# A change to a kernel

A Trainium2 kernel in raw Bass for eight cores. Each change is traced through the code before it is run; then its result is given, and at the end why.

## The inputs

From the reference program:

~~~python
kernel_name = 'mk_vit_tower_d4_tok_img256_r4_aff801'
~~~

The reference program's inputs, by name, type and shape, before any split over the cores:

~~~text
x: float32 [8, 64, 128, 64]
L0_tok_W: float32 [64, 1152]
L0_attn_Wq: float32 [64, 64]
L0_attn_bq: float32 [64]
L0_attn_Wk: float32 [64, 64]
L0_attn_bk: float32 [64]
L0_attn_Wv: float32 [64, 64]
L0_attn_bv: float32 [64]
L0_attn_Wo: float32 [64, 64]
L0_attn_bo: float32 [64]
L0_attn_shift_logits: float32 [4, 4]
L0_attn_alibi_slope: float32 [4]
L0_ffn_router_w: float32 [8, 64]
L0_ffn_w1: float32 [8, 64, 64]
L0_ffn_b1: float32 [8, 64]
L0_ffn_w2: float32 [8, 64, 64]
L0_ffn_b2: float32 [8, 64]
L1_attn_Wq: float32 [64, 64]
L1_attn_Wk: float32 [64, 64]
L1_attn_Wv: float32 [64, 64]
L1_attn_Wm: float32 [64, 64]
L1_attn_W1: float32 [128, 128]
L1_attn_W2: float32 [128, 64]
L1_attn_g1: float32 [64]
L1_attn_b1: float32 [64]
L1_attn_g2: float32 [64]
L1_attn_b2: float32 [64]
L1_ffn_Wg: float32 [8, 64]
L1_ffn_bg: float32 [8]
L1_ffn_W1: float32 [8, 256, 64]
L1_ffn_b1: float32 [8, 256]
L1_ffn_W2: float32 [8, 64, 256]
L1_ffn_b2: float32 [8, 64]
L2_attn_Wq: float32 [64, 64]
L2_attn_Wk: float32 [64, 64]
L2_ffn_Wg: float32 [64, 8]
L2_ffn_bg: float32 [8]
L2_ffn_W1: float32 [8, 64, 256]
L2_ffn_b1: float32 [8, 256]
L2_ffn_W2: float32 [8, 256, 64]
L2_ffn_b2: float32 [8, 64]
L3_attn_Wk: float32 [64, 64]
L3_attn_Wv: float32 [64, 64]
L3_attn_Wr: float32 [64, 64]
L3_attn_Wo: float32 [64, 64]
L3_attn_Wk_ffn: float32 [64, 256]
L3_attn_Wv_ffn: float32 [256, 64]
L3_attn_Wr_ffn: float32 [64, 64]
L3_attn_g1: float32 [64]
L3_attn_b1: float32 [64]
L3_attn_g2: float32 [64]
L3_attn_b2: float32 [64]
L3_attn_spatial_decay: float32 [64]
L3_attn_spatial_first: float32 [64]
L3_ffn_W1: float32 [64, 256]
L3_ffn_b1: float32 [256]
L3_ffn_Wg: float32 [256, 8]
L3_ffn_bg: float32 [8]
L3_ffn_Wd: float32 [8, 256, 64]
L3_ffn_bd: float32 [8, 64]
~~~

## The kernel

This version passes the check below. Parts that the changes do not touch are left out, as marked.

~~~python
# ... lines 1 to 3 stand in the diff
from contextlib import ExitStack
F32 = mybir.dt.float32
U32 = mybir.dt.uint32
FR = mybir.dt.float32r
ALU = mybir.AluOpType
ACT = mybir.ActivationFunctionType
AX = mybir.AxisListType.X
B = 1
CORES = 8
# ... lines 13 to 17 left out
L = V * NP
TT = L // 128
HALF = L // 2
# ... lines 21 to 25 left out
SHIFTS = (0, 4, 8, 12)
SMAX = SHIFTS[-1]
WINDOW = 64
QB = 32
NQ = L // QB
KW = QB + WINDOW
SW = KW + SMAX
LP = SMAX + L + WINDOW
# ... lines 34 to 39 stand in the diff
              ("svals", 4), ("pen", SW), ("selq", QB), ("keep", KW), ("keept", QB), ("left", SMAX),
              ("right", WINDOW), ("slope_row", 1), ("pos_row", 128)],
    "moe0": [("w1", E * C), ("w2", 4 * C), ("wr", E), ("b1", 4), ("b2", C), ("pick", 4 * 128), ("fold", C)],
    "attn1": [("wq", C), ("wkv", 2 * C), ("wm", C), ("w1x", 128), ("w1m", 128), ("w2", C), ("g1", 1), ("b1", 1),
              ("g2", C), ("b2", C), ("head", C)],
    "moe1": [("w1", E * HID), ("w2", 16 * C), ("wr", E), ("b1", 16), ("b2", 4), ("br", TT * E)],
    "attn2": [("wq", 128), ("wk", C)],
    "moe2": [("w1", E * HID), ("w2", 16 * C), ("wr", E), ("b1", 16), ("b2", 4), ("br", TT * E)],
    "attn3": [("wk", 128), ("wv", 128), ("wr", 128), ("wo", C), ("wkf", HID), ("wvf", 2 * C), ("wrf", C),
# ... lines 49 to 51 left out
def columns(image):
    at, out = 0, {}
# ... lines 54 to 57 left out
class Memory:
    def __init__(self, nc, ctx):
        self.nc, self.ctx, self.open = nc, ctx, []
        self.stored = nc.alloc_semaphore("stored")
        self.loaded = {n: nc.alloc_semaphore(f"loaded_{n}") for n in (*IMAGES, "ident", "iota", "pos")}
        self.h = self.sb("h", [128, B, TT, C])
        self.ident = self.sb("ident", [128, 128])
        self.halves = self.sb("halves", [128, TT])
        self.eps = self.sb("eps", [128, TT])
        self.carrier = self.sb("carrier", [128, 1])
        self.spare, self.tables = self.sb("spare", [128, 32]), 0
        self.eps_squared = self.sb("eps_squared", [128, 1])
        self.zeros = self.sb("zeros", [128, 256])
        self.iota = self.sb("iota", [128, TT, E])
        self.pos = self.sb("pos", [1, L])
        self.xn = self.sb("xn", [128, TT, C])
        self.xc = self.sb("xc", [128, TT, C])
        self.pick = self.sb("pick", [128, 4 * 128], FR)
        self.bs = self.sb("bs", [128, TT, 6])
        self.mv = self.sb("mv", [128, TT, 2])
        self.ve = self.sb("ve", [128, TT])
        self.rs = self.sb("rs", [128, TT])
        self.images = {n: self.sb(f"img_{n}", [128, columns(n)[1]]) for n in IMAGES}
        self.pairs = [ctx.enter_context(nc.psum_tensor(f"banks{k}", [128, 1024], F32)) for k in range(4)]
# ... lines 82 to 87 stand in the diff
    return t[:, r::2]
def of_half(t, g):
    return t[:, 4 * g:4 * g + 4]
def layernorm_vector(nc, dve, mem, m, sems, wait_source=None):
    normalise(nc, dve, mem, lambda g: of_half(mem.h[:, 0], g), lambda g: of_half(mem.xn, g), m, sems, wait_source)
def normalise(nc, dve, mem, source, out, m, sems, wait_source=None, part=of_half, doubled=False):
    steps = sems["ln_steps"]
    for g in range(2):
        if wait_source:
            wait_source(g)
        bs, mv, at = part(mem.bs, g), part(mem.mv, g), 6 * m + 3 * g
        for k in range(TT // 2):
            ins = nc.vector.bn_stats(bs[:, k, :], source(g)[:, k])
        ins.then_inc(steps, 1)
        dve.wait_ge(steps, at + 1)
        for k in range(TT // 2):
            ins = nc.vector.bn_aggr(mv[:, k, :], bs[:, k, :])
        ins.then_inc(steps, 1)
        dve.wait_ge(steps, at + 2)
        nc.vector.tensor_tensor(part(mem.xc, g), source(g), per_tile(mv[:, :, 0]), ALU.subtract).then_inc(steps, 1)
    for g in range(2):
        dve.wait_ge(sems["std_ready"], 2 * m + g + 1)
        nc.vector.reciprocal(part(mem.rs, g), part(mem.ve, g)).then_inc(sems["rstd_ready"], 1)
        dve.wait_ge(steps, 6 * m + 3 * g + 3)
        dve.wait_ge(sems["rstd_ready"], 2 * m + g + 1)
        centred, scale = part(mem.xc, g), per_tile(part(mem.rs, g))
        if doubled:
            centred = centred.unsqueeze(2).to_broadcast([128, TT // 2, 2, C])
            scale = part(mem.rs, g).unsqueeze(2).unsqueeze(3).to_broadcast([128, TT // 2, 2, C])
        nc.vector.tensor_tensor(out(g), centred, scale, ALU.mult).then_inc(sems["xn_ready"], 1)
def layernorm_scalar(nc, act, mem, m, sems, part=of_half, scale=1.0, eps=None):
    table_of(nc, mem, ACT.Sqrt)
    for g in range(2):
        act.wait_ge(sems["ln_steps"], 6 * m + 3 * g + 2)
        nc.scalar.activation(part(mem.ve, g), part(mem.mv, g)[:, :, 1], ACT.Sqrt, scale=scale,
                             bias=mem.eps[:, 0:1] if eps is None else eps).then_inc(sems["std_ready"], 1)
# ... lines 124 to 129 left out
def fill(nc, mem, bank, n):
    for _ in range(n):
        nc.tensor.matmul(bank[:, 0:256], mem.zeros[:, 0:128], mem.zeros[:], start=True, stop=True)
def open_sems(nc, mem, stage, names):
    sems = {n: nc.alloc_semaphore(f"{stage}_{n}") for n in names}
    mem.open.extend(sems.values())
    return sems
def close_sems(nc, mem):
    nc.clear_and_free_semaphores(mem.open)
    nc.all_engine_barrier()
    mem.open = []
def input_ready(dve, before):
    def wait(g):
        if before:
            signal, *counts = before.kept
            dve.wait_ge(signal, counts[g])
    return wait
class Stage:
    def __init__(self, kept, pool, vector, scalar, tensor, sync=None):
        self.kept = kept
        self.pool, self.vector, self.scalar, self.tensor, self.sync = pool, vector, scalar, tensor, sync
def weights_of(mem, stage):
    return lambda name, rows=slice(0, 128): image_part(mem, stage, name, rows)
def stage_tok(nc, mem, ctx, x, images):
    sb = lambda n, s: ctx.enter_context(nc.sbuf_tensor(n, s, F32))
# ... lines 155 to 157 left out
    S = open_sems(nc, mem, "tok", ("x_first", "x_second", "edge", "zeroed", "fold_psum", "folded",
                                   "tokens_psum", "tokens_ready", "turned", "kept"))
# ... lines 160 to 165 left out
    def load(sp, name):
        sp.dma_start(mem.images[name][:], images[name]).then_inc(mem.loaded[name], 16)
# ... lines 168 to 175 left out
    def on_sync(sp):
        load(sp, "tok")
        load_x(sp, 0, (0, 5))
        load_x(sp, 0, (5, 9))
        load_x(sp, 0, (9, 13))
        load_x(sp, 0, (13, 16))
        load_edge(sp, 0)
        sp.dma_start(mem.ident[:], images["ident"]).then_inc(mem.loaded["ident"], 16)
        load(sp, "attn0")
        sp.dma_start(mem.pos[:], images["pos"]).then_inc(mem.loaded["pos"], 16)
        load(sp, "moe0")
# ... lines 187 to 192 stand in the diff
        nc.gpsimd.memset(mem.eps[:], EPS)
        nc.gpsimd.memset(mem.eps_squared[:], EPS * EPS).then_inc(S["zeroed"], 1)
        attn0_zero(nc, pool, mem)
        pool.wait_ge(mem.loaded["moe0"], 16)
        nc.gpsimd.tensor_copy(mem.pick[:], image_part(mem, "moe0", "pick"))
    def on_vector(dve):
        dve.wait_ge(S["fold_psum"], 2)
        to, part = fold_part(1)
# ... lines 201 to 204 left out
        for s in range(2):
            nc.vector.tensor_copy(h[:, s], turned[:, 256 * s:256 * s + 256].rearrange("p (r q c) -> p r q c", r=2, q=2)
                                  ).then_inc(S["kept"], 1)
    def on_scalar(act):
# ... lines 209 to 214 left out
        to, part = fold_part(0)
# ... lines 216 to 222 left out
    def on_tensor(pe):
        pe.wait_ge(mem.loaded["tok"], 16)
# ... lines 225 to 246 left out
        pe.wait_ge(mem.loaded["ident"], 16)
        for s in range(2):
            pe.wait_ge(S["tokens_ready"], s + 1)
            for r in range(2):
                at = 256 * s + 128 * r
                last = nc.tensor.transpose(turned[:, at:at + 128], tokens[:, at:at + 128], mem.ident[:])
        last.then_inc(S["turned"], 1)
    return Stage((S["kept"], 1, 2), on_pool, on_vector, on_scalar, on_tensor, on_sync)
def image_part(mem, stage, name, rows=slice(0, 128)):
    at, n = columns(stage)[0][name]
# ... lines 257 to 275 left out
class Gate:
    def __init__(self, sb, top2):
        self.top2 = top2
        self.lg = sb("lg", [128, TT, E])
        self.m8 = sb("m8", [128, TT, 8])
        self.i8 = sb("i8", [128, TT, 8], U32)
        self.dif = sb("dif", [128, TT])
        self.ex = sb("ex", [128, TT, E])
        self.wtop = sb("wtop", [128, 2, TT])
        self.hot = sb("hot", [128, 2, TT, E])
        self.cw = sb("cw", [128, TT, E])
        self.parts = sb("cw_parts", [128, TT, 2, E], FR) if top2 else None
def gate_vector(nc, dve, mem, S, gate, scores, bias, whole=False):
    lg, m8, i8, dif, ex, wtop, hot, cw = gate.lg, gate.m8, gate.i8, gate.dif, gate.ex, gate.wtop, gate.hot, gate.cw
    k = [0]
    def step(ins):
        k[0] += 1
        ins.then_inc(S["gate"], 1)
# ... lines 294 to 311 left out
    if gate.top2:
        nc.vector.tensor_tensor(dif[:], m8[:, :, 0], m8[:, :, 1], ALU.subtract).then_inc(S["picked"], 1)
# ... lines 314 to 323 left out
        ins = nc.vector.tensor_tensor(cw[:], hot[:, 0], hot[:, 1], ALU.add)
# ... lines 325 to 333 left out
    else:
        own()
        nc.vector.tensor_tensor(lg[:], lg[:], per_tile(m8[:, :, 0], E), ALU.subtract).then_inc(S["picked"], 1)
# ... lines 337 to 381 left out
def stage_moe0(nc, mem, ctx, stage, before):
    PAIRS = E // 2
    sb = lambda n, s, d=F32: ctx.enter_context(nc.sbuf_tensor(f"{stage}_{n}", s, d))
# ... lines 385 to 391 left out
    S = open_sems(nc, mem, stage, LN_SEMS + XT_SEMS + GATE_SEMS + (
        "hidden", "hid_ready", "cwt_zeroed", "cwt_psum", "cwt_ready", "spread_psum", "weighed", "ot_psum", "ot_ready", "out_psum",
        "h_plus_xn", "kept"))
# ... lines 395 to 397 left out
    def on_pool(pool):
# ... lines 399 to 401 left out
    def on_vector(dve):
        dve.wait_ge(mem.loaded["iota"], 16)
# ... lines 404 to 413 left out
        for g in range(2):
            half = of_half(mem.h[:, 0], g)
            nc.vector.tensor_tensor(half, half, OUT[:, 256 * g:256 * g + 256].rearrange("p (t c) -> p t c", c=C), ALU.add
                                    ).then_inc(S["kept"], 1)
    def on_scalar(act):
        layernorm_scalar(nc, act, mem, 0, S)
        table_of(nc, mem, ACT.Gelu)
        act.wait_ge(mem.loaded[stage], 16)
# ... lines 422 to 430 left out
    def on_tensor(pe):
        pe.wait_ge(mem.loaded[stage], 16)
# ... lines 433 to 461 left out
    return Stage((S["kept"], 1, 2), on_pool, on_vector, on_scalar, on_tensor)
def stage_moe_wide(nc, mem, ctx, stage, before):
# ... lines 464 to 470 stand in the diff
    hid = sb("hid", [128, RING, L])
    ys = sb("ys", [128, 2, L])
    prod = sb("prod", [128, 2, TT, 2, C])
    gate = Gate(sb, True)
    S = open_sems(nc, mem, stage, LN_SEMS + XT_SEMS + GATE_SEMS + (
        "hidden", "hid_ready", "half_experts", "experts", "ys_ready", "y_turned", "weighed", "added", "summed", "kept"))
# ... lines 477 to 480 left out
    def cols(r):
        return slice(512 * r, 512 * r + 512)
    def tokens_of(p, part):
        return prod[:, p % 2, :, part].rearrange("p (r k) c -> p r k c", r=2)
    h_by_parity = mem.h[:, 0].rearrange("p (k r) c -> p r k c", r=2)
    def on_pool(pool):
        for p in range(LAST):
            pool.wait_ge(S["weighed"], p + 1)
            for part in range(2):
                if 2 * p + part:
# ... lines 491 to 497 stand in the diff
                    whole=True)
        dve.wait_ge(S["weights_ready"], 1)
        def weigh(p, tiles):
            nc.vector.tensor_tensor(prod[:, p % 2, tiles], YT.rearrange("p (j e c) -> p j e c", e=2, c=C)[:, tiles],
# ... lines 502 to 509 left out
        for r in range(2):
            dve.wait_ge(S["y_turned"], LAST + 1 + r)
            weigh(LAST, slice(4 * r, 4 * r + 4))
# ... lines 513 to 515 left out
            dve.wait_ge(S["summed"], r + 1)
            nc.vector.tensor_tensor(half, half, tokens_of(LAST, 1)[:, r], ALU.add).then_inc(S["kept"], 1)
# ... lines 518 to 524 stand in the diff
                u = (n - RING) // 2
                act.wait_ge(S["half_experts" if u % 2 == 0 else "experts"], u // 2 + 1)
# ... lines 527 to 530 left out
        def keep_outputs(p, at):
            act.wait_ge(S["experts"], p + 1 + (at.start > 0))
            nc.scalar.activation(ys[:, p % 2, at], Y[:, at], ACT.Identity, bias=b2[:, p:p + 1]).then_inc(S["ys_ready"], 1)
# ... lines 534 to 537 left out
        for u in range(1, UNITS):
# ... lines 539 to 541 left out
            if u % 2 and u < UNITS - 1:
# ... lines 543 to 545 left out
                keep_outputs(p, slice(0, L))
        act.wait_ge(S["y_turned"], LAST - 1)
# ... lines 548 to 554 stand in the diff
        def hidden(n):
            if n >= 2:
                pe.wait_ge(S["hid_ready"], n - 1)
            first_layer(nc, pe, w("w1"), xt, chunk_of(n), HB[n % 2]).then_inc(S["hidden"], 1)
        def half_unit(u, r):
            p, part = u // 2, u % 2
            for e in range(2):
                at = C * (4 * p + 2 * e + part)
                last = nc.tensor.matmul(Y[C * e:C * e + C, cols(r)], w2[:, at:at + C], hid[:, (2 * u + e) % RING, cols(r)],
# ... lines 564 to 573 left out
        def turn_outputs(p, r):
            for k in range(TT // 2):
                at = 512 * r + 128 * k
# ... lines 577 to 595 left out
        first, second = UNITS - 2, UNITS - 1
# ... lines 597 to 601 left out
        half_unit(first, 0)
        half_unit(second, 0).then_inc(S["experts"], 1)
        half_unit(first, 1)
# ... lines 605 to 607 left out
        half_unit(second, 1).then_inc(S["experts"], 1)
# ... lines 609 to 616 stand in the diff
    hid = sb("hid", [128, 2, L])
    cwt = sb("cwt", [TT * E, 128])
    prod = sb("prod", [128, 2, 512])
# ... lines 620 to 622 left out
    S = open_sems(nc, mem, stage, LN_SEMS + XT_SEMS + GATE_SEMS + (
        "hidden", "hid_ready", "experts", "weighed", "summed", "parted", "folding", "folded", "cwt_psum", "cwt_ready", "bias_psum", "h_plus_bias", "kept"))
# ... lines 625 to 628 left out
    def on_pool(pool):
        for n, j in enumerate(BY_SCALAR):
# ... lines 631 to 633 left out
            pool.wait_ge(S["folding"], 2 * n + 1)
# ... lines 635 to 642 stand in the diff
        def add_bias():
# ... lines 644 to 659 left out
        def keep(r):
# ... lines 661 to 664 left out
            nc.vector.tensor_tensor(half, half, res[:, 4 * r:4 * r + 4], ALU.add).then_inc(S["kept"], 1)
# ... lines 666 to 678 left out
        keep(1)
# ... lines 680 to 686 stand in the diff
            for c in range(2):
# ... lines 688 to 693 left out
        for n, j in enumerate(BY_SCALAR):
# ... lines 695 to 697 left out
            for e in range(E):
# ... lines 699 to 706 stand in the diff
        for c in range(2):
            first_layer(nc, pe, w("w1"), xt, c, HB[c]).then_inc(S["hidden"], 1)
        def score():
            fill(nc, mem, CT, 2)
# ... lines 711 to 735 left out
        pe.wait_ge(S["cwt_ready"], 1)
# ... lines 737 to 747 stand in the diff
    ks = sb("ks", [128, HALF])
    top = sb("top", [128, TT])
# ... lines 750 to 753 left out
    part = sb("part", [128, 2, 128])
    S = open_sems(nc, mem, stage, LN_SEMS + XT_SEMS + (
        "projected", "q_even", "q_odd", "k_ready", "scored", "topped", "exped", "p_turned", "pt_ready", "mixed",
        "part_ready", "gathered", "recip", "added"))
    TQ = mem.bank[0:2]
    SC = mem.pairs[1:3]
    PT = mem.bank[6:8]
# ... lines 761 to 764 left out
    def on_pool(pool):
        pass
    def on_vector(dve):
# ... lines 768 to 770 left out
        nc.vector.tensor_scalar(qs[:, cols(1)], TQ[1], C ** -0.5, None, ALU.mult).then_inc(S["q_odd"], 1)
        def maximum(u):
            dve.wait_ge(S["scored"], u + 1)
            nc.vector.tensor_reduce(top[:, u:u + 1], SC[u % 2][:], AX, ALU.max, negate=True).then_inc(S["topped"], 1)
        def copy_pt(u):
            dve.wait_ge(S["p_turned"], 2 * u + 2)
            nc.vector.tensor_copy(pt[:, u % 2, cols(1)], PT[1]).then_inc(S["pt_ready"], 1)
# ... lines 778 to 790 left out
    def on_scalar(act):
# ... lines 792 to 797 left out
        nc.scalar.activation(qs[:, cols(0)], TQ[0], ACT.Copy, scale=C ** -0.5).then_inc(S["q_even"], 1)
# ... lines 799 to 804 left out
        def copy_pt(u):
            act.wait_ge(S["p_turned"], 2 * u + 1)
            nc.scalar.activation(pt[:, u % 2, cols(0)], PT[0], ACT.Copy).then_inc(S["pt_ready"], 1)
        def copy_part(u):
# ... lines 809 to 811 left out
            nc.scalar.activation(part[:, u % 2], TQ[u % 2][:, 0:128], ACT.Copy).then_inc(S["part_ready"], 1)
        for u in range(TT + 2):
# ... lines 814 to 816 left out
                exponentials(u)
# ... lines 818 to 825 stand in the diff
            last = nc.tensor.matmul(KB[rows_of(r)], w("wk")[rows_of(r)], xt[rows_of(r)], start=True, stop=True)
        last.then_inc(S["projected"], 1)
        for r in range(2):
            nc.tensor.matmul(TQ[r], w("wq")[rows_of(r)], xt[rows_of(r)], start=True, stop=True
                             ).then_inc(S["projected"], 1)
        pe.wait_ge(S["k_ready"], 1)
        def score(u):
# ... lines 833 to 836 left out
            at = 512 * (u % 2) + 128 * (u // 2)
            for half in range(2):
                rows = rows_of(half)
                last = nc.tensor.matmul(SC[u % 2][:, cols(half)], qs[rows, at:at + 128], ks[rows], start=True, stop=True)
            last.then_inc(S["scored"], 1)
        def turn(u):
# ... lines 843 to 845 left out
            for half in range(2):
                for c in range(4):
                    at = 512 * half + 128 * c
# ... lines 849 to 864 left out
        for u in range(TT + 3):
# ... lines 866 to 873 left out
            if u > TT:
# ... lines 875 to 881 stand in the diff
    ke, kr, kf = (sb(n, [128, 2, TT // 2, C]) for n in ("ke", "kr", "kf"))
    vs = sb("vs", [128, 2, TT // 2, C + 1])
    kvm = sb("kvm", [128, C + H1])
    den, num = sb("den", [128, 2, TT // 2, H1]), sb("num", [128, TT, C])
    msgt = sb("msgt", [128, HALF])
    mg = sb("mg", [128, TT, C])
    mt, up = sb("mt", [128, HALF]), sb("up", [128, L])
    mn = sb("mn", [128, TT, C])
    S = open_sems(nc, mem, stage, LN_SEMS + XT_SEMS + (
        "ones", "relu", "q_psum", "q_parts", "q_feat", "kv_psum", "k_parts", "k_feat", "v_ready", "kv_sum", "kvm_ready",
        "num_psum", "den_ready", "den_inverse", "num_ready", "msg_turned", "msgt_ready", "merged", "mg_turned",
        "mt_ready", "up", "up_ready", "down", "scaled", "h_plus_xn", "h_plus_bias", "kept"))
    T = mem.bank[0:2]
    Q = mem.bank[2]
    UP = mem.bank[2:4]
# ... lines 897 to 899 left out
    def cols(r):
        return slice(512 * r, 512 * r + 512)
    def four(bank, width):
# ... lines 903 to 909 stand in the diff
        pool.wait_ge(S["h_plus_xn"], 1)
# ... lines 911 to 917 stand in the diff
            dve.wait_ge(S["k_parts"], r + 1)
# ... lines 919 to 930 left out
        for r in range(2):
# ... lines 932 to 935 left out
            nc.vector.reciprocal(den[:, r], den[:, r]).then_inc(S["den_inverse"], 1)
# ... lines 937 to 941 left out
        normalise(nc, dve, mem, lambda r: four(MO[r], C), lambda r: of_parity(mg, r), 1, S,
                  lambda r: dve.wait_ge(S["merged"], 1), of_parity)
# ... lines 944 to 946 left out
        normalise(nc, dve, mem, lambda r: four(MO[r], C), lambda r: of_parity(mn, r), 2, S,
                  lambda r: dve.wait_ge(S["down"], r + 1), of_parity)
        dve.wait_ge(S["h_plus_bias"], 1)
        for r in range(2):
            part = of_parity(mn, r)
# ... lines 952 to 955 left out
        for g in range(2):
            h = of_half(mem.h[:, 0], g)
            nc.vector.tensor_tensor(h, h, of_half(mn, g), ALU.add).then_inc(S["kept"], 1)
# ... lines 959 to 965 stand in the diff
            nc.scalar.activation(ke[:, r], four(KV[r], 2 * C)[:, :, 0:C], ACT.Exp).then_inc(S["k_parts"], 1)
# ... lines 967 to 975 left out
        layernorm_scalar(nc, act, mem, 1, S, of_parity)
# ... lines 977 to 979 left out
        for r in range(2):
            act.wait_ge(S["up"], r + 1)
            nc.scalar.activation(up[:, cols(r)], UP[r], ACT.Relu).then_inc(S["up_ready"], 1)
        layernorm_scalar(nc, act, mem, 2, S, of_parity)
# ... lines 984 to 990 stand in the diff
        for k in range(TT // 2):
# ... lines 992 to 1037 left out
        for r in range(2):
            nc.tensor.matmul(UP[r], w("w1m")[rows_of(r)], mt[rows_of(r)], start=False, stop=True).then_inc(S["up"], 1)
# ... lines 1040 to 1046 left out
    return Stage((S["kept"], 1, 2), on_pool, on_vector, on_scalar, on_tensor)
class Attn0:
    def __init__(self, mem, ctx):
        sb = lambda n, s, d=F32: ctx.enter_context(mem.nc.sbuf_tensor(f"attn0_{n}", s, d))
        self.xp = sb("xp", [128, SMAX + L])
        self.xs = sb("xs", [C + 1, L + WINDOW])
        self.bq = sb("bq", [128, 1])
        self.nslope = sb("nslope", [128, 1])
        self.setup = sb("setup", [128, 4, 4])
        self.smax, self.ssum, self.srec = sb("smax", [128, 1]), sb("ssum", [128, 1]), sb("srec", [128, 1])
        self.ws = sb("ws", [128, 4])
        self.ratio = sb("ratio", [128, 4])
        self.wrec = sb("wrec", [128, 1])
        self.pen = sb("pen", [128, SW], FR)
        self.ident = sb("ident", [128, 128], FR)
        self.qd = sb("qd", [128, NQ, H0, QB])
        self.kt = sb("kt", [128, LP])
        self.vw = sb("vw", [KW, NQ, C + 1])
        self.ctx_t = sb("ctx_t", [C + 1, L])
        self.cn = sb("cn", [128, 2, 4, C])
        self.zeroed, self.steps, self.exped = (mem.nc.alloc_semaphore(f"early_{n}") for n in ("zeroed", "steps", "setup_exp"))
def attn0_zero(nc, pool, mem):
# ... lines 1069 to 1077 left out
    for n, first in enumerate(SHIFTS):
        last = SHIFTS[n + 1] if n < 3 else L
        pool.wait_ge(zeroed, 6 + n)
        nc.gpsimd.memset(own.xs[C:C + 1, first:last], n + 1.0).then_inc(zeroed, 1)
    for n, (part, block_at) in enumerate(((64, NQ - 2), (32, NQ - 1), (64, NQ - 1))):
# ... lines 1083 to 1085 left out
def attn0_setup_vector(nc, dve, mem):
# ... lines 1087 to 1089 left out
    dve.wait_ge(mem.loaded["attn0"], 16)
# ... lines 1091 to 1108 left out
    dve.wait_ge(mem.loaded["ident"], 16)
# ... lines 1110 to 1119 left out
def stage_attn0(nc, mem, ctx, stage, before):
    sb = lambda n, s, d=F32: ctx.enter_context(nc.sbuf_tensor(f"{stage}_{n}", s, d))
# ... lines 1122 to 1128 left out
    top = sb("top", [128, 2, 4])
# ... lines 1130 to 1134 left out
    S = open_sems(nc, mem, stage, LN_SEMS + (
        "turned", "xp_even", "xp_odd", "near_ready", "far_ready", "xs_near", "xs_far", "q_psum", "k_psum", "q_first", "q_second", "k_first",
        "k_second", "v_psum", "v_scalar", "v_vector", "scored", "topped", "exped", "mixing", "mixed", "in_window",
        "p_turned", "pt_ready", "pt_masked", "valued", "rec_ready", "sel_ready", "cn_ready", "cn_second", "ctx_psum", "ctx_ready",
        "out_psum", "added"))
# ... lines 1140 to 1158 left out
    def on_pool(pool):
# ... lines 1160 to 1179 left out
    def on_vector(dve):
# ... lines 1181 to 1192 left out
        def queries(part):
            dve.wait_ge(S["q_psum"], 2)
            for hd in range(H0):
                rows = head_rows(hd)
# ... lines 1197 to 1203 left out
        def mix(n):
# ... lines 1205 to 1207 left out
            for k in range(1, 4):
                at = SMAX - SHIFTS[k]
# ... lines 1210 to 1247 left out
        for hd in range(H0 // 2, H0):
            rows, cols = head_rows(hd), slice(DH0 * hd, DH0 * hd + DH0)
# ... lines 1250 to 1256 left out
    def on_scalar(act):
# ... lines 1258 to 1265 left out
        for part in range(2):
            for hd in range(H0):
                rows = head_rows(hd)
# ... lines 1269 to 1271 left out
        def values(m):
            to, part = value_part(m)
            act.wait_ge(S["v_psum"], m + 1)
            nc.scalar.activation(to, part, ACT.Copy).then_inc(S["v_scalar"], 1)
        def exponentials(n):
# ... lines 1277 to 1279 left out
            for k in range(4):
                nc.scalar.activation(e[:, n % 2, k, :], SB[n % 2][:, SW * k:SW * k + SW], ACT.Exp,
                                     bias=top[:, n % 2, k:k + 1]).then_inc(S["exped"], 1)
# ... lines 1283 to 1287 left out
        def own_heads(n):
# ... lines 1289 to 1291 left out
            for hd in range(H0 if n < LAST else H0 // 2):
                rows, cols = head_rows(hd), slice(DH0 * hd, DH0 * hd + DH0)
# ... lines 1294 to 1315 left out
    def on_tensor(pe):
        pe.wait_ge(mem.loaded[stage], 16)
        pe.wait_ge(mem.loaded["pos"], 16)
        for half in range(2):
# ... lines 1320 to 1322 left out
        for half in range(2):
# ... lines 1324 to 1332 left out
        for half in range(2):
# ... lines 1334 to 1338 left out
        def values(m):
            for b in range(8 * m, 8 * m + 8):
                last = nc.tensor.matmul(VB[m][0:KW, C * (b % 8):C * (b % 8) + C], xs[:, QB * b:QB * b + KW],
                                        w("wv", slice(0, C + 1)), start=True, stop=True)
            last.then_inc(S["v_psum"], 1)
# ... lines 1344 to 1379 left out
        def gather(n):
# ... lines 1381 to 1384 left out
            for k in range(4):
                at = 128 * (n % 4) + QB * k
# ... lines 1387 to 1427 left out
        fill(nc, mem, SB[0], 2)
        gather(LAST)
        fill(nc, mem, SB[0], 2)
        pe.wait_ge(S["ctx_ready"], 2)
        for u in range(TT):
            at = 512 * (u % 2) + 128 * (u // 2)
            last = nc.tensor.matmul(SB[0][:, C * u:C * u + C], ctx_t[:, at:at + 128], w("wo", slice(0, C + 1)),
                                    start=True, stop=True)
        last.then_inc(S["out_psum"], 1)
# ... lines 1437 to 1443 stand in the diff
    ht = sb("ht", [128, HALF])
    wu, wrow = sb("wu", [128, 2]), sb("wrow", [128, HALF])
    o, p, q = (sb(n, [128, HALF + 1]) for n in ("o", "p", "q"))
    a1, e1, a2, e2, top, ev, num, den, sr = (
        sb(n, [128, HALF]) for n in ("a1", "e1", "a2", "e2", "top", "ev", "num", "den", "sr"))
    sy = sb("sy", [128, HALF])
    h2 = sb("h2", [128, HALF])
    relu, kk = sb("relu", [128, 4, HALF]), sb("kk", [128, 2, L])
    th, gated = sb("th", [128, 2, TT // 2, C]), sb("gated", [128, TT, C])
    S = open_sems(nc, mem, stage, LN_SEMS + (
        "consts", "x0_var", "x0_rstd", "x0_ready", "turned", "ht_ready", "kvr", "wkv", "logs", "exps", "sr_ready",
        "sy_ready", "x1_psum", "x1_ready", "turned2", "h2_ready", "up", "relu_ready", "kk_ready", "gate_psum",
        "th_ready", "down", "h_plus_x1", "gated", "kept"))
    ZT = mem.bank[0:2]
    K, VALUE, R = mem.bank[2:5]
# ... lines 1459 to 1462 left out
    UP = mem.bank[4:8]
    def in_halves(t, half, r):
        return t[C * half:C * half + C].rearrange("c (v m two) -> c two m v", m=8, two=2)[:, r]
    def bank_half(bank, half, rows):
        return bank_mv(bank[rows])[:, :, V // 2 * half:V // 2 * (half + 1)]
    def by_tile(bank):
        return bank.rearrange("p (t c) -> p t c", c=C)
    def on_pool(pool):
# ... lines 1471 to 1474 left out
        nc.gpsimd.tensor_tensor(rs0[:], ve0[:], mem.halves[:], ALU.pow).then_inc(S["x0_rstd"], 1)
# ... lines 1476 to 1482 stand in the diff
        nc.vector.tensor_scalar(wu[:, 0:1], w("decay"), 1.0 / L, None, ALU.mult)
# ... lines 1484 to 1491 stand in the diff
                                    w("b1")[first_half], ALU.mult, ALU.add).then_inc(S["ht_ready"], 1)
# ... lines 1493 to 1495 left out
        def step(ins):
# ... lines 1497 to 1506 stand in the diff
        dve.wait_ge(S["kvr"], 1)
        dve.wait_ge(S["consts"], 2)
        n = scan(o, 0, wrow, K, -1e38, ALU.add, ALU.max)
        dve.wait_ge(S["wkv"], n)
        n = hand_on(o)
# ... lines 1512 to 1523 stand in the diff
        n = step(nc.vector.tensor_tensor(ev[:], e2[:], VALUE, ALU.mult))
        q0 = scan(q, 0, a2, e2, 0.0, ALU.mult, ALU.add)
        dve.wait_ge(S["wkv"], n)
        p0 = scan(p, 0, a2, ev, 0.0, ALU.mult, ALU.add)
# ... lines 1528 to 1532 left out
        q1 = scan(q, 1, a2, e2, 0.0, ALU.mult, ALU.add)
        dve.wait_ge(S["wkv"], p0)
# ... lines 1535 to 1543 stand in the diff
        dve.wait_ge(S["wkv"], n)
        n = step(nc.vector.tensor_tensor(num[:], num[:], ev[:], ALU.add))
        dve.wait_ge(S["wkv"], d)
        d = step(nc.vector.reciprocal(den[:], den[:]))
        dve.wait_ge(S["wkv"], d)
        n = step(nc.vector.scalar_tensor_tensor(num[:], num[:], 0.5, den[:], ALU.mult, ALU.mult))
        dve.wait_ge(S["wkv"], n)
        dve.wait_ge(S["sr_ready"], 1)
        for r in range(2):
            for half in range(2):
                ins = nc.vector.scalar_tensor_tensor(
# ... lines 1555 to 1562 left out
        normalise(nc, dve, mem, lambda r: of_parity(x1, r), lambda r: of_parity(z, r), 1, S,
                  lambda r: dve.wait_ge(S["x1_ready"], r + 1), of_parity)
# ... lines 1565 to 1567 left out
        for c in range(2):
            for r in range(2):
                dve.wait_ge(S["relu_ready"], 2 * c + r + 1)
                nc.vector.tensor_tensor(kk[:, c, 512 * r:512 * r + 512], UP[2 * c + r], relu[:, 2 * c + r], ALU.mult
                                        ).then_inc(S["kk_ready"], 1)
        dve.wait_ge(S["h_plus_x1"], 1)
        for r in range(2):
            dve.wait_ge(S["th_ready"], r + 1)
            dve.wait_ge(S["down"], r + 1)
            nc.vector.scalar_tensor_tensor(of_parity(gated, r), th[:, r], 1.0, by_tile(DOWN[r][:, 0:256]),
                                           ALU.add, ALU.mult).then_inc(S["gated"], 1)
            dve.wait_ge(S["gated"], r + 1)
# ... lines 1580 to 1586 stand in the diff
        for half in range(2):
            nc.scalar.activation(in_halves(ht, half, 0), bank_half(ZT[0], half, first_half), ACT.Identity,
                                 bias=w("b1")[first_half], scale=w("g1")[first_half]).then_inc(S["ht_ready"], 1)
        for n, log in enumerate((a2, e2, a1, e1)):
            act.wait_ge(S["logs"], n + 1)
# ... lines 1592 to 1594 left out
        layernorm_scalar(nc, act, mem, 1, S, of_parity)
# ... lines 1596 to 1598 left out
        for n in range(4):
            act.wait_ge(S["up"], n + 1)
            nc.scalar.activation(relu[:, n], UP[n], ACT.Relu).then_inc(S["relu_ready"], 1)
# ... lines 1602 to 1604 left out
    def on_tensor(pe):
        def columns_of(u):
# ... lines 1607 to 1618 stand in the diff
            nc.tensor.matmul(bank, w(name), ht[:], start=True, stop=True).then_inc(S["kvr"], 1)
        fill(nc, mem, UP[3], 43)
# ... lines 1621 to 1626 left out
        fill(nc, mem, UP[3], 11)
# ... lines 1628 to 1645 left out
        fill(nc, mem, DOWN[0], 3)
        pe.wait_ge(S["kk_ready"], 4)
        for r in range(2):
            for k in range(TT // 2):
                for c in range(2):
                    last = nc.tensor.matmul(DOWN[r][:, columns_of(k)], kk[:, c, 512 * r + 128 * k:512 * r + 128 * k + 128],
# ... lines 1652 to 1667 stand in the diff
        with ExitStack() as group:
            mem.attn0 = Attn0(mem, group)
            tok = stage_tok(nc, mem, group, x, images)
            attn0 = stage_attn0(nc, mem, group, "attn0", tok)
            moe0 = stage_moe0(nc, mem, group, "moe0", attn0)
            with nc.Block() as block:
                @block.sync
                def _(sp):
                    tok.sync(sp)
                @block.gpsimd
                def _(pool):
                    tok.pool(pool)
                    attn0.pool(pool)
                    moe0.pool(pool)
                @block.vector
                def _(dve):
                    tok.vector(dve)
                    attn0.vector(dve)
                    moe0.vector(dve)
                @block.scalar
                def _(act):
                    tok.scalar(act)
                    attn0.scalar(act)
                    moe0.scalar(act)
                @block.tensor
                def _(pe):
# ... lines 1694 to 1725 stand in the diff
        at, n = columns(image)[0][name]
        value = np.asarray(value)
        img[image][r0:r0 + value.shape[0], at + c0:at + c0 + value.shape[1]] = value
    def both(image, name, value, c0=0):
        put(image, name, value, 0, c0)
        put(image, name, value, 64, c0)
    def every(image, name, row):
        put(image, name, np.broadcast_to(np.asarray(row).reshape(1, -1), (128, np.asarray(row).size)))
# ... lines 1734 to 1739 left out
    for half in range(2):
# ... lines 1741 to 1770 left out
    every("moe3", "br", np.tile(np.asarray(a["L3_ffn_bg"]), TT))
# ... lines 1772 to 1845 left out
~~~

## The check

Each version is built for the chip and then run in the instruction-level simulator with its race detector on. The run must end, and the outputs must be finite and agree with the reference within bounds. A version can fail by a data race, a semaphore race, a deadlock, NaN or inf, wrong values, a read of memory that it has not written, or a refusal by the build. The simulator fills memory that was never written with NaN and refuses most reads of bytes that still belong to an earlier tile.

## Change 1, to the kernel above

~~~diff
--- before.py
+++ after.py
@@ -1,3 +1,4 @@
+import math
 import numpy as np
 import concourse.bass as bass
 from concourse import mybir
@@ -34,6 +35,7 @@
 MASKED = -32768.0
 H1, D1 = 8, 8
 ATT_EPS = 1e-6
+ATTN_ROOM, MOE_ROOM = 15000, 11600
 IMAGES = {
     "tok": [("wk", 8 * C), ("dft", 128)],
     "attn0": [("wq", 128), ("wk", 128), ("wv", C), ("wo", C), ("bq", 1), ("bk", 1), ("slope", 1), ("shift", 4),
@@ -82,6 +84,25 @@
         self.bank = [self.pairs[k // 2][:, 512 * (k % 2):512 * (k % 2) + 512] for k in range(8)]
     def sb(self, name, shape, dt=F32):
         return self.ctx.enter_context(self.nc.sbuf_tensor(name, shape, dt))
+class Room:
+    def __init__(self, nc, ctx, name, size):
+        self.size, self.at = size, 0
+        self.all = ctx.enter_context(nc.sbuf_tensor(name, [128, size], F32))
+    def clear(self):
+        self.at = 0
+        return self.take
+    def take(self, name, shape, dt=F32):
+        rows, *dims = shape
+        n = math.prod(dims)
+        part = self.all[0:rows, self.at:self.at + n]
+        self.at += n
+        assert self.at <= self.size, name
+        if dt is not F32:
+            part = part.bitcast(dt)
+        letters = "abcd"[:len(dims)]
+        if len(dims) > 1:
+            part = part.rearrange(f"p ({' '.join(letters)}) -> p {' '.join(letters)}", **dict(zip(letters, dims)))
+        return part
 def per_tile(stat, width=C):
     return stat.unsqueeze(2).to_broadcast([128, stat.shape[1], width])
 def of_parity(t, r):
@@ -187,6 +208,8 @@
         sp.dma_start(mem.iota[:].rearrange("p t e -> p (t e)"), images["iota"]).then_inc(mem.loaded["iota"], 16)
         for name in ("attn1", "moe1", "attn2", "moe2", "attn3", "moe3"):
             load(sp, name)
+        for name in ("attn1", "moe1", "attn2", "moe2", "attn3", "moe3"):
+            sp.wait_ge(mem.loaded[name], 16)
     def on_pool(pool):
         nc.gpsimd.memset(mem.zeros[:], 0.0).then_inc(S["zeroed"], 1)
         nc.gpsimd.memset(mem.halves[:], -0.5)
@@ -464,7 +487,7 @@
     PAIRS, CHUNKS, UNITS, RING = E // 2, 2 * E, E, 6
     LAST = PAIRS - 1
     relu = stage == "moe1"
-    sb = lambda n, s, d=F32: ctx.enter_context(nc.sbuf_tensor(f"{stage}_{n}", s, d))
+    sb = mem.moe_room.clear()
     w = weights_of(mem, stage)
     b1, w2, b2 = w("b1"), w("w2"), w("b2")
     xt = sb("xt", [128, HALF])
@@ -491,7 +514,6 @@
                     pool.wait_ge(S["added"], 2 * p + part)
                 nc.gpsimd.tensor_tensor(h_by_parity, h_by_parity, tokens_of(p, part), ALU.add).then_inc(S["added"], 1)
     def on_vector(dve):
-        dve.wait_ge(mem.loaded[stage], 16)
         layernorm_vector(nc, dve, mem, 0, S, input_ready(dve, before))
         pairs_vector(nc, dve, S, T, xt)
         gate_vector(nc, dve, mem, S, gate, mem.pairs[2].rearrange("p (r x) -> p r x", r=2)[:, :, 0:TT // 2 * E], w("br"),
@@ -518,7 +540,6 @@
     def on_scalar(act):
         layernorm_scalar(nc, act, mem, 0, S)
         table_of(nc, mem, ACT.Tanh if relu else ACT.Gelu)
-        act.wait_ge(mem.loaded[stage], 16)
         pairs_scalar(nc, act, S, T, xt)
         def evict(n):
             if n >= RING:
@@ -548,7 +569,6 @@
         for r in range(2):
             keep_outputs(LAST, cols(r))
     def on_tensor(pe):
-        pe.wait_ge(mem.loaded[stage], 16)
         fill(nc, mem, mem.bank[4], 20 if relu else 11)
         turn_pairs(nc, pe, mem.xn, mem, S, T)
         pe.wait_ge(S["xt_ready"], 2)
@@ -609,8 +629,8 @@
         pe.wait_ge(S["ys_ready"], LAST + 2)
         turn_outputs(LAST, 1).then_inc(S["y_turned"], 1)
     return Stage((S["kept"], 2, 2), on_pool, on_vector, on_scalar, on_tensor)
-def stage_moe3(nc, mem, ctx, stage, before):
-    sb = lambda n, s, d=F32: ctx.enter_context(nc.sbuf_tensor(f"{stage}_{n}", s, d))
+def stage_moe3(nc, mem, ctx, stage, before, out):
+    sb = mem.moe_room.clear()
     w = weights_of(mem, stage)
     b1, wr, w2, b2d = w("b1"), w("wr"), w("w2"), w("b2", slice(0, TT * E))
     xt = sb("xt", [128, HALF])
@@ -635,8 +655,18 @@
             nc.gpsimd.tensor_tensor(part[:, 0:2], part[:, 0:2], part[:, 2:4], ALU.add).then_inc(S["folding"], 1)
             pool.wait_ge(S["folding"], 2 * n + 2)
             nc.gpsimd.tensor_tensor(res[:, j], part[:, 0], part[:, 1], ALU.add).then_inc(S["folded"], 1)
+    def store(queue, r, half):
+        rows = slice(64 * half, 64 * half + 64)
+        queue.dma_start(out[0].rearrange("(v k s r) c -> r s v k c", k=4, s=2, r=2)[r, half],
+                        of_parity(mem.h[rows, 0], r)).then_inc(mem.stored, 16)
+    def on_sync(sp):
+        sp.wait_ge(S["kept"], 1)
+        for half in range(2):
+            store(sp, 0, half)
+        sp.wait_ge(S["kept"], 2)
+        store(sp, 1, 0)
+        sp.wait_ge(mem.stored, 64)
     def on_vector(dve):
-        dve.wait_ge(mem.loaded[stage], 16)
         layernorm_vector(nc, dve, mem, 0, S, input_ready(dve, before))
         pairs_vector(nc, dve, S, T, xt)
         gate_vector(nc, dve, mem, S, gate, SC[:, 0:TT * E].rearrange("p (r x) -> p r x", r=2), w("br"))
@@ -680,7 +710,6 @@
     def on_scalar(act):
         layernorm_scalar(nc, act, mem, 0, S)
         table_of(nc, mem, ACT.Gelu)
-        act.wait_ge(mem.loaded[stage], 16)
         pairs_scalar(nc, act, S, T, xt)
         for r in range(2):
             cols = slice(512 * r, 512 * r + 512)
@@ -699,8 +728,9 @@
                 ins = nc.scalar.activation(parts[:, n % 2, e], Y[j % 5][:, C * e:C * e + C], ACT.Copy,
                                            scale=gate.cw[:, j, e:e + 1])
             ins.then_inc(S["parted"], 1)
+        act.wait_ge(S["kept"], 2)
+        store(act, 1, 1)
     def on_tensor(pe):
-        pe.wait_ge(mem.loaded[stage], 16)
         fill(nc, mem, mem.bank[7], 12)
         turn_pairs(nc, pe, mem.xn, mem, S, T)
         pe.wait_ge(S["xt_ready"], 2)
@@ -737,11 +767,11 @@
         nc.tensor.matmul(BB, cwt[:], b2d, start=True, stop=True).then_inc(S["bias_psum"], 1)
         for j in range(4, TT):
             experts(j)
-    return Stage((S["kept"], 2, 2), on_pool, on_vector, on_scalar, on_tensor)
+    return Stage((S["kept"], 2, 2), on_pool, on_vector, on_scalar, on_tensor, on_sync)
 def bank_mv(bank):
     return bank.rearrange("c (m v) -> c m v", m=8)
 def stage_attn2(nc, mem, ctx, stage, before):
-    sb = lambda n, s, d=F32: ctx.enter_context(nc.sbuf_tensor(f"{stage}_{n}", s, d))
+    sb = mem.attn_room.clear()
     w = weights_of(mem, stage)
     xt = sb("xt", [128, HALF])
     qs = sb("qs", [128, L])
@@ -818,8 +848,7 @@
             if u >= 2:
                 copy_part(u - 2)
     def on_tensor(pe):
-        pe.wait_ge(mem.loaded[stage], 16)
-        fill(nc, mem, PT[0], 7)
+        fill(nc, mem, TQ[0], 7)
         turn_pairs(nc, pe, mem.xn, mem, S, T)
         pe.wait_ge(S["xt_ready"], 2)
         for r in range(2):
@@ -875,7 +904,7 @@
                 gather(u - 3)
     return Stage((S["added"], 4, 8), on_pool, on_vector, on_scalar, on_tensor)
 def stage_attn1(nc, mem, ctx, stage, before):
-    sb = lambda n, s, d=F32: ctx.enter_context(nc.sbuf_tensor(f"{stage}_{n}", s, d))
+    sb = mem.attn_room.clear()
     w = weights_of(mem, stage)
     xt = sb("xt", [128, HALF])
     qe, qr, qf = sb("qe", [128, HALF]), sb("qr", [128, HALF]), sb("qf", [128, HALF])
@@ -903,7 +932,6 @@
         return bank[:, 0:4 * width].rearrange("p (k c) -> p k c", c=width)
     xn = mem.xn
     def on_pool(pool):
-        pool.wait_ge(mem.loaded[stage], 16)
         nc.gpsimd.memset(vs[:], 1.0).then_inc(S["ones"], 1)
         pool.wait_ge(S["xn_ready"], 2)
         nc.gpsimd.tensor_tensor(mem.h[:, 0], mem.h[:, 0], xn[:], ALU.add).then_inc(S["h_plus_xn"], 1)
@@ -911,7 +939,6 @@
         nc.gpsimd.tensor_tensor(mem.h[:, 0], mem.h[:, 0], w("b2").unsqueeze(1).to_broadcast([128, TT, C]), ALU.add
                                 ).then_inc(S["h_plus_bias"], 1)
     def on_vector(dve):
-        dve.wait_ge(mem.loaded[stage], 16)
         layernorm_vector(nc, dve, mem, 0, S, input_ready(dve, before))
         pairs_vector(nc, dve, S, T, xt)
         for r in range(2):
@@ -959,7 +986,6 @@
     def on_scalar(act):
         layernorm_scalar(nc, act, mem, 0, S)
         table_of(nc, mem, ACT.Exp)
-        act.wait_ge(mem.loaded[stage], 16)
         pairs_scalar(nc, act, S, T, xt)
         for r in range(2):
             act.wait_ge(S["kv_psum"], r + 1)
@@ -984,7 +1010,6 @@
     def on_tensor(pe):
         def tile(k):
             return slice(128 * k, 128 * k + 128)
-        pe.wait_ge(mem.loaded[stage], 16)
         fill(nc, mem, UP[1], 6)
         turn_pairs(nc, pe, xn, mem, S, T)
         pe.wait_ge(S["xt_ready"], 2)
@@ -1437,7 +1462,7 @@
     return Stage((S["added"], 1, 2), on_pool, on_vector, on_scalar, on_tensor)
 def stage_attn3(nc, mem, ctx, stage, before):
     first_half, second_half = slice(0, C), slice(C, 128)
-    sb = lambda n, s: ctx.enter_context(nc.sbuf_tensor(f"{stage}_{n}", s, F32))
+    sb = mem.attn_room.clear()
     w = weights_of(mem, stage)
     x0, z, x1 = sb("x0", [128, TT, C]), sb("z", [128, TT, C]), sb("x1", [128, TT, C])
     ve0, rs0 = sb("ve0", [128, TT]), sb("rs0", [128, TT])
@@ -1476,7 +1501,8 @@
         pool.wait_ge(S["x1_ready"], 2)
         nc.gpsimd.tensor_tensor(mem.h[:, 0], mem.h[:, 0], x1[:], ALU.add).then_inc(S["h_plus_x1"], 1)
     def on_vector(dve):
-        dve.wait_ge(mem.loaded[stage], 16)
+        normalise(nc, dve, mem, lambda r: of_parity(mem.h[:, 0], r), lambda r: of_parity(z, r), 0, S,
+                  input_ready(dve, before), part=of_parity)
         nc.vector.memset(o[first_half, 0:1], -1e38)
         nc.vector.memset(p[first_half, 0:1], 0.0)
         nc.vector.memset(q[first_half, 0:1], 0.0)
@@ -1484,8 +1510,6 @@
         nc.vector.tensor_scalar(wu[:, 1:2], w("first"), 1.0 / L, None, ALU.mult).then_inc(S["consts"], 1)
         dve.wait_ge(S["consts"], 1)
         nc.vector.tensor_copy(wrow[:], wu[:, 0:1].to_broadcast([128, HALF])).then_inc(S["consts"], 1)
-        normalise(nc, dve, mem, lambda r: of_parity(mem.h[:, 0], r), lambda r: of_parity(z, r), 0, S,
-                  part=of_parity)
         dve.wait_ge(S["turned"], 2)
         for half in range(2):
             nc.vector.tensor_scalar(in_halves(ht, half, 1), bank_half(ZT[1], half, first_half), w("g1")[first_half],
@@ -1497,10 +1521,10 @@
             done[0] += 1
             ins.then_inc(S["wkv"], 1)
             return done[0]
-        before, after = slice(0, HALF), slice(1, HALF + 1)
+        ahead, behind = slice(0, HALF), slice(1, HALF + 1)
         def scan(state, half, decay, add, first, op0, op1):
             rows = slice(C * half, C * half + C)
-            return step(nc.vector.tensor_tensor_scan(state[rows, after], decay[rows], add[rows],
+            return step(nc.vector.tensor_tensor_scan(state[rows, behind], decay[rows], add[rows],
                                                      state[rows, 0:1] if half else first, op0, op1))
         def hand_on(state):
             return step(nc.vector.tensor_copy(state[second_half, 0:1], state[first_half, HALF:HALF + 1]))
@@ -1512,12 +1536,12 @@
         dve.wait_ge(S["wkv"], n)
         n = scan(o, 1, wrow, K, -1e38, ALU.add, ALU.max)
         dve.wait_ge(S["wkv"], n)
-        nc.vector.scalar_tensor_tensor(a2[:], o[:, before], wu[:, 0:1], o[:, after], ALU.add, ALU.subtract
+        nc.vector.scalar_tensor_tensor(a2[:], o[:, ahead], wu[:, 0:1], o[:, behind], ALU.add, ALU.subtract
                                        ).then_inc(S["logs"], 1)
-        nc.vector.tensor_tensor(e2[:], K, o[:, after], ALU.subtract).then_inc(S["logs"], 1)
-        n = step(nc.vector.scalar_tensor_tensor(top[:], K, wu[:, 1:2], o[:, before], ALU.add, ALU.max))
+        nc.vector.tensor_tensor(e2[:], K, o[:, behind], ALU.subtract).then_inc(S["logs"], 1)
+        n = step(nc.vector.scalar_tensor_tensor(top[:], K, wu[:, 1:2], o[:, ahead], ALU.add, ALU.max))
         dve.wait_ge(S["wkv"], n)
-        nc.vector.tensor_tensor(a1[:], o[:, before], top[:], ALU.subtract).then_inc(S["logs"], 1)
+        nc.vector.tensor_tensor(a1[:], o[:, ahead], top[:], ALU.subtract).then_inc(S["logs"], 1)
         nc.vector.scalar_tensor_tensor(e1[:], K, wu[:, 1:2], top[:], ALU.add, ALU.subtract).then_inc(S["logs"], 1)
         dve.wait_ge(S["exps"], 2)
         dve.wait_ge(S["kvr"], 2)
@@ -1535,9 +1559,9 @@
         p1 = scan(p, 1, a2, ev, 0.0, ALU.mult, ALU.add)
         dve.wait_ge(S["exps"], 4)
         dve.wait_ge(S["wkv"], q1)
-        d = step(nc.vector.tensor_tensor(den[:], a1[:], q[:, before], ALU.mult))
+        d = step(nc.vector.tensor_tensor(den[:], a1[:], q[:, ahead], ALU.mult))
         dve.wait_ge(S["wkv"], p1)
-        step(nc.vector.tensor_tensor(num[:], a1[:], p[:, before], ALU.mult))
+        step(nc.vector.tensor_tensor(num[:], a1[:], p[:, ahead], ALU.mult))
         n = step(nc.vector.tensor_tensor(ev[:], e1[:], VALUE, ALU.mult))
         dve.wait_ge(S["wkv"], d)
         d = step(nc.vector.tensor_tensor(den[:], den[:], e1[:], ALU.add))
@@ -1580,7 +1604,6 @@
             h = of_parity(mem.h[:, 0], r)
             nc.vector.scalar_tensor_tensor(h, of_parity(gated, r), 0.5, h, ALU.mult, ALU.add).then_inc(S["kept"], 1)
     def on_scalar(act):
-        act.wait_ge(mem.loaded[stage], 16)
         layernorm_scalar(nc, act, mem, 0, S, of_parity, 1.0 + EPS, mem.eps_squared[:])
         table_of(nc, mem, ACT.Exp)
         act.wait_ge(S["turned"], 1)
@@ -1607,12 +1630,11 @@
             return slice(C * u, C * u + C)
         for r in range(2):
             if r == 0:
-                fill(nc, mem, UP[3], 10)
+                fill(nc, mem, K, 10)
             pe.wait_ge(S["xn_ready"], r + 1)
             for k in range(TT // 2):
                 last = nc.tensor.transpose(ZT[r][0:C, 128 * k:128 * k + 128], z[:, 2 * k + r], mem.ident[:])
             last.then_inc(S["turned"], 1)
-        pe.wait_ge(mem.loaded[stage], 16)
         fill(nc, mem, UP[3], 3)
         pe.wait_ge(S["ht_ready"], 4)
         for bank, name in ((K, "wk"), (VALUE, "wv"), (R, "wr")):
@@ -1652,16 +1674,6 @@
                                             w("wvf")[:, C * c:C * c + C], start=(c == 0), stop=(c == 1))
             last.then_inc(S["down"], 1)
     return Stage((S["kept"], 2, 2), on_pool, on_vector, on_scalar, on_tensor)
-def stage_out(nc, mem, out):
-    with ExitStack() as ctx:
-        block = ctx.enter_context(nc.Block())
-        @block.sync
-        def _(sp):
-            for s in range(2):
-                sp.dma_start(out[0].rearrange("(v k s r) c -> s v k r c", k=4, s=2, r=2)[s],
-                             mem.h[64 * s:64 * s + 64, 0].rearrange("p (k r) c -> p k r c", r=2)
-                             ).then_inc(mem.stored, 16)
-            sp.wait_ge(mem.stored, 32)
 def program(nc, x, images, out):
     with ExitStack() as ctx:
         mem = Memory(nc, ctx)
@@ -1694,32 +1706,38 @@
                     tok.tensor(pe)
                     attn0.tensor(pe)
                     moe0.tensor(pe)
+            mem.open.extend(mem.loaded.values())
             close_sems(nc, mem)
-        for attn, moe, attn_name, moe_name in ((stage_attn1, stage_moe_wide, "attn1", "moe1"),
-                                               (stage_attn2, stage_moe_wide, "attn2", "moe2"),
-                                               (stage_attn3, stage_moe3, "attn3", "moe3")):
-            with ExitStack() as group:
-                first = attn(nc, mem, group, attn_name, None)
-                second = moe(nc, mem, group, moe_name, first)
-                with nc.Block() as block:
-                    @block.gpsimd
-                    def _(pool):
-                        first.pool(pool)
-                        second.pool(pool)
-                    @block.vector
-                    def _(dve):
-                        first.vector(dve)
-                        second.vector(dve)
-                    @block.scalar
-                    def _(act):
-                        first.scalar(act)
-                        second.scalar(act)
-                    @block.tensor
-                    def _(pe):
-                        first.tensor(pe)
-                        second.tensor(pe)
-                close_sems(nc, mem)
-        stage_out(nc, mem, out)
+        with ExitStack() as group:
+            mem.attn_room = Room(nc, group, "attn_room", ATTN_ROOM)
+            mem.moe_room = Room(nc, group, "moe_room", MOE_ROOM)
+            attn1 = stage_attn1(nc, mem, group, "attn1", None)
+            moe1 = stage_moe_wide(nc, mem, group, "moe1", attn1)
+            attn2 = stage_attn2(nc, mem, group, "attn2", moe1)
+            moe2 = stage_moe_wide(nc, mem, group, "moe2", attn2)
+            attn3 = stage_attn3(nc, mem, group, "attn3", moe2)
+            moe3 = stage_moe3(nc, mem, group, "moe3", attn3, out)
+            stages = (attn1, moe1, attn2, moe2, attn3, moe3)
+            with nc.Block() as block:
+                @block.sync
+                def _(sp):
+                    moe3.sync(sp)
+                @block.gpsimd
+                def _(pool):
+                    for stage in stages:
+                        stage.pool(pool)
+                @block.vector
+                def _(dve):
+                    for stage in stages:
+                        stage.vector(dve)
+                @block.scalar
+                def _(act):
+                    for stage in stages:
+                        stage.scalar(act)
+                @block.tensor
+                def _(pe):
+                    for stage in stages:
+                        stage.tensor(pe)
 def weight_images(a):
     img = {n: np.zeros((128, columns(n)[1]), np.float32) for n in IMAGES}
     def put(image, name, value, r0=0, c0=0):
~~~

### Trace

1. Hunks in order.
 - `import math`; constants `ATTN_ROOM, MOE_ROOM = 15000, 11600`; class `Room`, which carves access patterns from one SBUF tensor.
 - Tok sync: six added waits on `mem.loaded`.
 - moe_wide, moe3, attn1, attn2, attn3: `sb` becomes a room's `take`; `loaded` waits go.
 - moe3: four output DMAs on SP and ACT, signalling `stored`, with `on_sync` passed to Stage.
 - attn2: warm-up fill moves from `PT[0]` (bank 6) to `TQ[0]` (bank 0). attn3: `UP[3]` (bank 7) to `K` (bank 2).
 - attn3: `normalise` goes ahead of the memsets and gains `input_ready`; slices are renamed `ahead`, `behind`.
 - `program`: the `loaded` semaphores join `mem.open`; six stages share one block; `stage_out` is gone.

2. Sizes, with C=64, TT=8, L=1024, HALF=512, and E=8 (`b1` has 16 columns, CHUNKS = 2E). attn3: x0, z, x1 1536; ve0, rs0 16; ht 512; wu 2; wrow 512; o, p, q 1539; nine of 512 4608; sy 512; h2 512; relu 2048; kk 2048; th 512; gated 512. Sum 14869, under 15000. attn1: 512+1536+1536+520+72+64+512·4+1024+512 = 7824. moe_wide: 512+6144+2048+2048 = 10752, gate 64+64+64+8+64+16+128+64+128 = 600, total 11352, under 11600. The printed part of attn2 is 2312; a few buffers are left out, with over 12000 words of room.

3. Total SBUF: rooms 26600·4 = 106400 B. Images are about 13000 words, 52 kB; fixed buffers about 3650 words, 15 kB. Near 173 kB against the roughly 208 KiB usable per the Trainium skill's SBUF page. The first group is freed before the rooms open. Space is not an issue.

4. `take`: `[128, 2, 8, 2, 64]` uses letters a to d, four dims, the maximum. `[128, 512]` skips the rearrange. U32 and FR are 4-byte types, so `bitcast` keeps n. `cwt` takes rows 0:64 from partition 0. Slicing such as `qs[rows, at:at+128]` and `t[:, r::2]` works on patterns whose dim 0 is the partition.

5. Are weights present without per-stage waits? SP waits 16 on each of attn1 to moe3 inside the first block; block end and the barrier in `close_sems` follow. Clearing `mem.loaded`: tok, ident, pos and attn0 are awaited in PE or DVE code, moe0 by Pool and PE, iota by DVE in moe0, the rest by SP. All twelve reach 16 before the clear. The later stages' printed `loaded` waits are all deleted, so none can wait on a cleared count.

6. Semaphore count: roughly 34 + 22·2 + 20 + 29 + 25, about 150 for six stages, plus a few. The core has 256, of which some are reserved. Stage names keep moe1 and moe2 apart.

7. New seam moe1→attn2. The Stage tuple is `(S["kept"], 2, 2)`, so DVE waits for 2 before its first `bn_stats`. `kept` follows `summed`, the last `weigh`, `y_turned` 5 (LAST=3), and `ys_ready` before it. PE, ACT and DVE work of moe1 is therefore behind it; Pool's adds to h are Pool's only accesses there, and the waits linking them to `summed` lie in left-out lines. ACT's `layernorm_scalar` first issues a table load on its spare memory, then waits on the new `ln_steps`. Pool is `pass`. Apart from that ACT instruction on its spare memory, only PE runs ahead, with the fill.

8. Does the bank 0 fill race with moe1? PE reaches it just after `turn_outputs(LAST, 1)`, while DVE may still read YT in `weigh`. YT holds 1024 words, a pair; so does Y; HB holds two pairs. Their assignment is left out. Scores and the early fill sit in pair 2, which fits HB = pairs 0 and 1, Y = pair 2, YT = pair 3. Under that map bank 0 is HB[0], last read by the eviction of chunk 14; PE needs that chunk's `hid` in the final `half_unit` calls, so the read is over. The old bank 6 would have collided with YT, and the edit moves away from it.

9. Seam moe2→attn3: `fill(nc, mem, K, 10)` writes bank 2, HB[1] under the same map. Chunk 15's eviction precedes the last `half_unit(second, …)`. ZT transposes wait for `xn_ready`, and fills of `UP[3]` come only after those, behind `kept` 2. The memsets of o, p, q now follow `normalise`, so they cannot overwrite attn2's bytes early. `normalise` needs only `std_ready`, from ACT, whose `ln_steps` wait is fed by the same DVE code; nothing in it needs `consts`.

10. Room reuse two stages apart: attn2's ks and qs come after xt, which is after `kept` of moe1, hence after attn1's `kept`. moe2's hid comes after moe2's xt, after attn2's `added`. attn1's early `memset(vs[:])` is the first use of that room, after the barrier. Shared mv and ve: ACT overwrites ve only after the new `ln_steps`, which DVE issues after its older `reciprocal` has been awaited.

11. Name shadowing: `input_ready(dve, before)` needs the parameter. The local `before = slice(...)` would have made it unbound; the rename closes that in every printed use.

12. Store shapes. `out[0]` as "(v k s r) c -> r s v k c" has v=64; `[r, half]` gives [64, 4, 64]. Source `mem.h[rows, 0][:, r::2]` is [64, 4, 64], tile 2k+r. The old store mapped partition 64s+v, tile 2k+r to the same token.

13. Is h of parity 0 final at `kept` 1? `keep(r)` adds `res[:, 4r:4r+4]` to `half`, defined in a left-out line. If that were `of_half`, tiles 4 and 6 would be stored early. But moe_wide uses j = 4r+k against `"p (k r) c -> p r k c"`, attn0 uses `512 * (u % 2) + 128 * (u // 2)`, and moe3 builds its gate from the same r-major scores. So res index 4r+k belongs to tile 2k+r, and `half` must be the parity slice for a correct result. The first store then reads bytes disjoint from `keep(1)`.

14. `stored`: three DMAs on SP and one on ACT, 16 each, one wait at 64 that only all four can satisfy. ACT's wait for `kept` 2 comes after its last `parted`, which DVE or Pool may need, so no cycle forms.

15. Weighing: no printed line leads to a failure. The riskiest new access is the early fill at the two seams, closed by PE's need of the last `hid` chunks before `half_unit(second, 1)`; next is the parity store, closed by `sp.wait_ge(S["kept"], 1)`. Residual risk lies in the unseen bank map and `keep`. The forecast is a pass.

Verdict before the run: it passes the check (chance of passing: 82 in 100).

### Result

The version passed the check.

## Why change 1 passed

A near version failed with a data race:

~~~text
PsumBankConflict: PSUM bank conflict (core 0): PE WRITE(banks3) and the earlier DVE READ(banks3) both use PSUM bank 6, partitions 0-31, and nothing orders them: the earlier instruction is DVE instruction #295 and engine PE is only synchronized with DVE instructions through #294.
Prior Instruction I-1361 : DVE TensorTensor wait:S[moe1_y_turned]>=4 out=[dt.float32@moe_room_set+9728:[[11600, 128], [1, 512]]] in=[dt.float32@banks3_set:[[1024, 128], [1, 512]], dt.float32@moe_room_set+11166:[[11600, 128], [8, 4], [1, 2], [0, 64]]] op=AluOpType.mult  update:S[moe1_weighed]++1
[cut]
~~~

From that version to this one:

~~~diff
--- before.py
+++ after.py
@@ -849,5 +849,5 @@
                 copy_part(u - 2)
     def on_tensor(pe):
-        fill(nc, mem, PT[0], 7)
+        fill(nc, mem, TQ[0], 7)
         turn_pairs(nc, pe, mem.xn, mem, S, T)
         pe.wait_ge(S["xt_ready"], 2)
@@ -1631,5 +1631,5 @@
         for r in range(2):
             if r == 0:
-                fill(nc, mem, UP[3], 10)
+                fill(nc, mem, K, 10)
             pe.wait_ge(S["xn_ready"], r + 1)
             for k in range(TT // 2):
~~~

Joining six stages into one `nc.Block()` removes the barrier of `close_sems` between moe1 and attn2. PE's last moe1 work is `turn_outputs(LAST, 1)`. It then meets attn2's warm-up `fill`, which waits for nothing, while DVE may still be reading the turned outputs.

The near version filled `PT[0]`, which is `mem.bank[6]`. The message names a PE write and a DVE read of bank 6. The read is moe1's `weigh(LAST, …)` for r = 0: it waits for `moe1_y_turned` 4 = LAST + 1, and its output at 9728 is `prod` (from 8704) plus 1024, so `p % 2` is 1. PE was ordered with DVE only through #294, and the read is #295. The PE instruction is cut off, but of the two fills that the repair moves only this one writes bank 6, and with both moved the check passes, so it is that fill.

`fill(nc, mem, TQ[0], 7)` moves the write to bank 0. In attn3 `UP[3]`, bank 7, becomes `K`, bank 2; that seam has no message. Banks 0 and 2 are likely the hidden buffers `HB`, whose final evictions PE needs before its last `half_unit` calls.

The rule is in the message and the Trainium skill's PSUM page: two engines must be ordered on a bank and quadrant. In the earlier kernel the same fills were protected by block end and barrier.

On a chip. No chip run of this version is shown, and a pass in the simulator leaves that open.

The trace in hindsight. The forecast was right. Step 8 decided it: it placed YT in pair 3 and said "The old bank 6 would have collided with YT", which the near version's message bears out.

The recounts hold: 14869, 7824, 11352 and 2312 words, twelve loaded semaphores, 64 on `stored`. The message's operand at 11166 also fits: `cw` starts at 11160, plus expert 6.

Steps 8 and 9 guessed the place of HB; step 3's image total, step 6's semaphore count, step 7's Pool link and step 13's `half` rested on left-out lines. The pass shows that space and semaphores sufficed, that the checker found the fills in banks 0 and 2 ordered, and that the parity store gave right values.

To carry over. When separate blocks are merged and the barrier between them goes, list each engine's first unwaited instruction in the next stage, warm-up matmuls included, and check that its PSUM bank's last reader in the previous stage is already ordered with that engine.
